# A change to a kernel

A Trainium2 kernel in raw Bass. Each change is traced through the code before it is run; then its result is given, and at the end why.

## The inputs

From the reference program:

~~~python
kernel_name = 'mk_gnn_resnorm_d1_gnn_r8_120e50'
_drawn_inputs = setup_inputs
def setup_inputs(seed: int=0):
    np.random.seed(seed)
    _w = jnp.asarray
    def _rec_inputs():
        import jax
        import jax.numpy as jnp
        _gk = jax.random.key(seed)
        x = -0.000202 + 1 * jax.random.normal(jax.random.fold_in(_gk, 1), (6250, 128), jnp.float32)
        src = jax.random.randint(jax.random.fold_in(_gk, 2), (100000,), 0, 6250, jnp.int32)
        dst = jnp.minimum((6250 * jax.random.uniform(jax.random.fold_in(_gk, 3), (100000,)) ** 2.0).astype(jnp.int32), 49999)
        _o = jnp.argsort(dst, stable=True)
        src = src[_o]
        dst = dst[_o]
        edge_attr_128 = -8.16379e-05 + 0.999858 * jax.random.normal(jax.random.fold_in(_gk, 12), (100000, 128), jnp.float32)
        return (x, src, dst, edge_attr_128)
    x, src, dst, edge_attr_128 = _rec_inputs()
    def _L0_gnn_setup():
        import jax, jax.numpy as jnp
        import numpy as np
        N, E, D = (6250, 100000, 128)
        SLOPE = 0.2
        key = jax.random.key(seed)
        ks = jax.random.split(key, 8)
        x = jax.random.normal(ks[0], (N, D), dtype=jnp.float32)
        alpha = jax.random.normal(ks[1], (E, D), dtype=jnp.float32)
        Wl = jax.random.normal(ks[2], (D, D), dtype=jnp.float32) / np.sqrt(D).astype(np.float32)
        bl = jax.random.normal(ks[3], (D,), dtype=jnp.float32) * 0.01
        Wr = jax.random.normal(ks[4], (D, D), dtype=jnp.float32) / np.sqrt(D).astype(np.float32)
        br = jax.random.normal(ks[5], (D,), dtype=jnp.float32) * 0.01
        src = jax.random.randint(ks[6], (E,), 0, N, dtype=jnp.int64)
        dst = jax.random.randint(ks[7], (E,), 0, N, dtype=jnp.int64)
        return {'x': x, 'alpha': alpha, 'Wl': Wl, 'bl': bl, 'Wr': Wr, 'br': br, 'src': src, 'dst': dst}
    _L0_gnn_all = _L0_gnn_setup()
    _L0_gnn_in = {k: v for k, v in _L0_gnn_all.items() if k in ('Wl', 'bl', 'Wr', 'br')}
    del _L0_gnn_all
    return {'x': x, 'src': src, 'dst': dst, 'edge_attr_128': edge_attr_128, 'L0_gnn_Wl': _L0_gnn_in['Wl'], 'L0_gnn_bl': _L0_gnn_in['bl'], 'L0_gnn_Wr': _L0_gnn_in['Wr'], 'L0_gnn_br': _L0_gnn_in['br']}
def setup_inputs(seed=0):
    import zlib
    import numpy as np
    out = dict(_drawn_inputs(seed))
    spreads = {}
    factors = {'L0_gnn_bl': 8.0, 'L0_gnn_br': 8.0}
    for name, (base, spread) in spreads.items():
        noise = np.random.default_rng([zlib.crc32(name.encode()), seed]).standard_normal(out[name].shape)
        drawn = base * np.exp(spread * noise) if base else spread * noise
        out[name] = jnp.asarray(drawn.astype(out[name].dtype))
    for name, factor in factors.items():
        out[name] = (out[name] * factor).astype(out[name].dtype)
    return out
~~~

## The kernel

This version passes the check below. Parts that the changes do not touch are left out, as marked.

~~~python
def build_gnn_layer(nc, x, src, dst, edge_attr, w_left, b_left, w_right, b_right, out):
    from contextlib import ExitStack
    import concourse.bass as bass
    from concourse import mybir
    f32, i32, bf16 = mybir.dt.float32, mybir.dt.int32, mybir.dt.bfloat16
    ALU = mybir.AluOpType
    ACT = mybir.ActivationFunctionType
    EngineType = mybir.EngineType
    P = 128
    N, D = x.shape
    E = src.shape[0]
    BLOCKS = -(-N // P)
    ROWS_LAST = N - (BLOCKS - 1) * P
    WIDE = 4
    CHUNKS = -(-E // (8 * P)) * 8
    SHORT = CHUNKS * P - E
    CR, SR = CHUNKS // 8, SHORT // 8
    SPLIT = SHORT * (P - 1)
    PAIRS = CHUNKS + BLOCKS - 1
# ... lines 20 to 32 stand in the diff
    TINY = 1.0e-15
    FAR = 16384.0
    CW = 2 * P + 1
# ... lines 36 to 41 stand in the diff
    READY = [(CH * (c + 1) + CHUNKS - 2) // WIDE for c in range(CH)]
    assert D == P and SHORT % 8 == 0 and PAIRS % 8 == 0 and BLOCKS % CH == 0
    assert CR <= P and PR <= P and ROWS_LAST < P and SPLIT + (CHUNKS - SHORT) * P == E
    rows_dram = nc.dram_tensor("gather_rows", [N, ROW], f32, kind="Internal").ap()
    chunk_dram = nc.dram_tensor("chunk_rows", [CHUNKS, CW], i32, kind="Internal").ap()
    line_dram = nc.dram_tensor("step_lines", [STEPS, 5 * GE], bf16, kind="Internal").ap()
    ctx = ExitStack()
    with ctx:
        def sb(name, shape, dt=f32):
            return ctx.enter_context(nc.sbuf_tensor(name, shape, dt))
        def pb(name, shape=(P, 512), dt=f32):
# ... lines 53 to 67 stand in the diff
        nodeT = sb("nodeT", [P, P], bf16)
# ... lines 69 to 75 stand in the diff
        z = sb("z", [P, GE])
        gap = sb("gap", [P, 2])
        factor = sb("factor", [P, 2])
        had = sb("had", [P, 2, 1])
        ex = sb("ex", [P, 2, 2, WIDE, D])
        step_t = sb("step_t", [P, STEPS * 4], i32)
# ... lines 82 to 108 stand in the diff
        step_f = sb("step_f", [PR, 4, 2, 4])
        step_i = sb("step_i", [PR, 4, 2, 4], i32)
        stats = sb("stats", [P, CH, 6])
        mv = sb("mv", [P, 2, CH, 2])
        logs = sb("logs", [P, 2, CH])
# ... lines 114 to 120 stand in the diff
        iota_i = xg_f[:, 0:PAIRS].bitcast(i32)
# ... lines 122 to 132 stand in the diff
        halves = lambda a: a.rearrange("p (s j) e -> p s (j e)", s=2)
        y = attr_f[:, 0:2 * CH * D].rearrange("p (c b d) -> p c b d", c=2, b=CH)
# ... lines 135 to 141 left out
        ps_left = [ps_sT, ps_u[0]]
        ps_right = [ps_u[1][:, :], ps_q[:, :], ps_w[:, 0, :], ps_w[:, 1, :]]
        ps_wT = ps_q
        ps_count = ps_w
        ps_col = ps_w[:, 1, 400:408]
# ... lines 147 to 160 stand in the diff
        line_in = [sem(f"line_in{i}") for i in range(LINES)]
        edge_in = [sem(f"edge_in{i}") for i in range(EDGES)]
        rows_in = [sem(f"rows_in{i}") for i in range(SLOTS)]
        q_ps = sem("q_ps"); qT_ps = sem("qT_ps"); oh_ok = sem("oh_ok"); ohT_ok = sem("ohT_ok")
        u_ps = sem("u_ps"); v_ok = sem("v_ok"); s_ok = sem("s_ok"); sT_ps = sem("sT_ps")
        F_ok = sem("F_ok"); B_ok = sem("B_ok"); z_ok = sem("z_ok"); gap_ok = sem("gap_ok"); fixed = sem("fixed"); had_ok = sem("had_ok")
# ... lines 167 to 173 stand in the diff
              .rearrange("p (b d) -> p b d", b=CH) for c in range(CH)]
        SURE = "the tables are counted on the chip from dst, whose values are nodes"
        def regs(engine, at, tops):
            loaded = nc.values_load_multi_w_load_instructions(
                at, engines=[engine], min_val=0, max_val=max(tops), skip_runtime_bounds_check_because=SURE)[1]
            return [nc.s_assert_within(a, min_val=0, max_val=b, skip_runtime_bounds_check_because=SURE)
                    for a, b in zip(loaded, tops)]
        LAST = (SPARE, BLOCKS * P, P, BLOCKS * P)
        def has(k):
            return 0 <= k < STEPS
        block = ctx.enter_context(nc.Block())
# ... lines 185 to 191 stand in the diff
                b0, b1 = c * CH, min((c + 1) * CH, BLOCKS - 1)
                if c == CH - 1:
                    sp.wait_ge(c_set, 1)
                    sp.dma_start(x_all[0:ROWS_LAST, BLOCKS - 1, :], x[(BLOCKS - 1) * P:N, :])\
# ... lines 196 to 221 stand in the diff
                if k >= ATTRS:
                    sp.wait_ge(v_ok, k - ATTRS + 1)
                for i in range(WIDE):
                    sp.dma_start(attr[:, k % ATTRS, i, :], edge_attr[bass.ds(first[i], P), :])\
# ... lines 226 to 255 left out
            for c in range(CH):
                b0, b1 = c * CH, min((c + 1) * CH, BLOCKS - 1)
                sp.wait_ge(msg_ok, STEPS - SLOTS + 1 + c)
                if c == CH - 1:
                    sp.dma_start(xf[c][0:ROWS_LAST, CH - 1, :], x[(BLOCKS - 1) * P:N, :]).then_inc(xf_in[c], 16)
                sp.dma_start(xf[c][:, 0:b1 - b0, :],
                             x[b0 * P:b1 * P, :].rearrange("(b p) d -> p b d", p=P)).then_inc(xf_in[c], 16)
# ... lines 263 to 268 stand in the diff
                sp.dma_start(out[b0 * P:b1 * P, :].rearrange("(b p) d -> p b d", p=P),
                             y[:, c % 2, 0:b1 - b0, :]).then_inc(out_s[c % 2], 16)
            sp.wait_ge(out_s[0], 16 * 5)
            sp.wait_ge(out_s[1], 16 * 3)
        @block.gpsimd
        def _(pool):
# ... lines 275 to 287 left out
            G = nc.gpsimd
# ... lines 289 to 295 left out
            for j, source in ((1, n2), (2, iota_n)):
                after(G.tensor_scalar(n_part[:, :], source[:, :], ident[:, j:j + 1], None, ALU.mult))
                after(G.tensor_tensor(total[:, :], total[:, :], n_part[:, :], ALU.add))
# ... lines 299 to 305 stand in the diff
                pool.indirect_dma_start(
                    out=pair_i[:, t, :], out_offset=None, in_=chunk_dram,
# ... lines 308 to 314 stand in the diff
                if k == 5:
                    pool.wait_ge(lines_out, 16)
# ... lines 317 to 320 left out
                for i in range(WIDE):
                    pool.indirect_dma_start(
# ... lines 323 to 334 stand in the diff
            pe.wait_ge(c_set, 1)
            pe.wait_ge(w_in_s, 32)
            for h in range(2):
                nc.tensor.transpose(ps_wT[:, h * D:(h + 1) * D], w_in[:, h, :], ident[:, :]).then_inc(wT_ps, 1)
            def flip(q):
# ... lines 340 to 344 left out
                for b in blocks:
                    last = nc.tensor.transpose(ps_x[q % 2][:, (b % QUAD) * P:(b % QUAD + 1) * P],
                                               x_all[:, b, :], ident[:, :])
                last.then_inc(xT_ps, 1)
            def left(q):
                pe.wait_ge(xT_sb, q + 1)
                if q >= 2:
# ... lines 352 to 376 stand in the diff
                last.then_inc(t_ps, 1)
            flip(0)
            flip(1)
            pe.wait_ge(wT_sb, 1)
            for q in range(QUADS):
# ... lines 382 to 384 left out
                if q in (1, 2):
                    for j in range(0, 4) if q == 1 else range(4, 8):
                        pe.wait_ge(hits_ok, j + 1)
                        for t in range(8):
                            last = nc.tensor.matmul(ps_col[0:PR, t:t + 1], hits[:, j, t * PR:(t + 1) * PR], ones_b[0:CR, 0:1],
                                                    start=(j == 0 and t == 0), stop=(j == 7), skip_group_check=True)
# ... lines 391 to 407 stand in the diff
            pe.wait_ge(c_set, 2)
            def opening(c):
                pe.wait_ge(xf_in[c], 16 + 16 * (c == CH - 1))
                if c == 0:
                    pe.wait_ge(v_ok, STEPS)
                if c == 1:
                    pe.wait_ge(z_ok, STEPS)
                    pe.wait_ge(oh_ok, STEPS)
                if c == 2:
                    pe.wait_ge(msg_ok, STEPS)
                if c == 3:
# ... lines 419 to 426 stand in the diff
                    at, place = numbers[0:4], numbers[4:8]
                if has(k + 1):
# ... lines 429 to 431 left out
                    for i in range(WIDE):
                        last = nc.tensor.transpose(ps_sT[:, i * P:(i + 1) * P], s[:, (k + 1) % 2, i, :], ident[:, :])
                    last.then_inc(sT_ps, 1)
                if has(k + 4):
# ... lines 436 to 441 left out
                    nc.tensor.matmul(ps_q[:, :], nodeT[:, :], edge[:, j, :], start=True, stop=True).then_inc(qT_ps, 1)
                if has(k + 3):
                    u, j = ps_u[(k + 3) % 2], (k + 3) % SLOTS
# ... lines 445 to 458 stand in the diff
                    if k >= 1:
                        pe.wait_ge(msg_ok, k)
                    for i in range(WIDE):
                        last = nc.tensor.transpose(ps_z[:, i * D:(i + 1) * D], z[:, i * P:(i + 1) * P], ident[:, :])
                    last.then_inc(z_ps, 1)
                if has(k + 1):
# ... lines 465 to 468 left out
                    for i in range(WIDE):
                        last = nc.tensor.matmul(ps_q[:, i * P:(i + 1) * P], edge[:, j, i * P:(i + 1) * P], node[:, :],
                                                start=(i == 0), stop=(i == WIDE - 1), skip_group_check=True)
# ... lines 472 to 478 stand in the diff
                        pe.wait_ge(kept, k - 1)
                    for c in range(2):
                        for i in range(WIDE):
                            columns = ps_w[:, c, 0:P] if i == 0 else ps_w[:, c, bass.ds(place[i], P)]
# ... lines 483 to 502 stand in the diff
                act.dma_start(dst_rows[r0:r1, :, 0:P - 1], bass.AP(dst.tensor, 8 * r0 * (P - 1) - 1,
                                                                  [[8 * (P - 1), r1 - r0], [P - 1, 8], [1, P - 1]]))\
                    .then_inc(p_in, 16)
# ... lines 506 to 514 left out
            def turned(q):
                n = min(QUAD, BLOCKS - q * QUAD)
                act.wait_ge(xT_ps, q + 1)
# ... lines 518 to 567 stand in the diff
                    act.wait_ge(qT_ps, k + 5)
# ... lines 569 to 572 left out
                if has(k - 2):
                    new, at = left_over[k - 2]
                    act.wait_ge(rest_ok, k - 1)
                    nc.scalar.activation(acc[:, :, bass.ds(new, P)], ps_w[:, :, bass.ds(at, P)], ACT.Copy).then_inc(kept, 1)
                if has(k):
# ... lines 578 to 585 left out
                    nc.scalar.activation(gap[:, k % 2:k % 2 + 1], B[:, (k - 1) % 3, GE - 1:GE], ACT.Relu,
                                         bias=B[:, k % 3, 0:1], scale=-1.0).then_inc(gap_ok, 1)
# ... lines 588 to 633 left out
            for c in range(CH):
                act.wait_ge(var_ok, c + 1)
                if c >= 2:
                    act.wait_ge(shift_ok, c - 1)
                nc.scalar.activation(logs[:, c % 2, :], mv[:, c % 2, :, 1], ACT.Ln, bias=eps[:, 0:1]).then_inc(logs_ok, 1)
# ... lines 639 to 650 stand in the diff
        @block.vector
        def _(dve):
            n_dv = [0]
            def chained(ins):
                n_dv[0] += 1
                ins.then_inc(dv, 1)
                dve.wait_ge(dv, n_dv[0])
# ... lines 658 to 664 left out
            V.memset(line[:, :, GE:GE + 2], 0.0).then_inc(const_ok, 1)
            dve.wait_ge(const_ok, 1)
            dve.wait_ge(c_iota, 2)
# ... lines 668 to 716 stand in the diff
            V.tensor_copy(chunk_at[:, :], chunk).then_inc(at_ok, 1)
            V.tensor_tensor(row(5), eight_f[0:PR, :], chunk, ALU.subtract)
            V.tensor_scalar(row(6), chunk, float(SHORT), None, ALU.min)
# ... lines 720 to 722 left out
            V.scalar_tensor_tensor(out=step_f[:, 0, :, :], in0=two(chunk), scalar=float(P), in1=two(row(6)),
                                   op0=ALU.mult, op1=ALU.subtract)
            V.tensor_copy(step_f[:, 1, :, :], two(row(5)))
# ... lines 726 to 735 stand in the diff
            V.memset(B[:, 2, GE - 1:GE], -BIG).then_inc(edge_ok, 1)
            dve.wait_ge(pair_in, 128)
            V.tensor_copy(src_f, pair_i[:, :, 0:P]).then_inc(srcf_ok, 1)
# ... lines 739 to 765 left out
            V.tensor_tensor(sq, halves(rel2), halves(rel2), ALU.mult).then_inc(sq_ok, 1)
# ... lines 767 to 772 stand in the diff
                dve.wait_ge(rows_out[q], 16)
            V.memset(acc[:, :, SPARE:SPARE + 4], 0.0).then_inc(spare_ok, 1)
            dve.wait_ge(spare_ok, 1)
            def body(k):
# ... lines 777 to 804 left out
                if has(k + 2):
# ... lines 806 to 810 left out
                    V.tensor_tensor(v[:, :], ps_u[(k + 2) % 2][:, :], attr[:, j, :, :].rearrange("p i d -> p (i d)"),
                                    ALU.mult).then_inc(v_ok, 1)
            for k in range(-2, STEPS + 1):
# ... lines 814 to 836 stand in the diff
                    dve.wait_ge(var_ok, c)
# ... lines 838 to 845 stand in the diff
                if c >= 2:
                    dve.wait_ge(logs_ok, c - 1)
                    dve.wait_ge(shift_ok, c - 1)
# ... lines 849 to 855 stand in the diff
    import concourse.bacc as bacc
# ... lines 857 to 868 left out
~~~

## The check

Each version is built for the chip and then run in the instruction-level simulator with its race detector on. The run must end, and the outputs must be finite and agree with the reference within bounds. A version can fail by a data race, a semaphore race, a deadlock, NaN or inf, wrong values, a read of memory that it has not written, or a refusal by the build. The simulator fills memory that was never written with NaN and refuses most reads of bytes that still belong to an earlier tile.

## Change 1, to the kernel above

~~~diff
--- before.py
+++ after.py
@@ -20,13 +20,12 @@
     STEPS = PAIRS // WIDE
     PR = PAIRS // 8
     GE = WIDE * P
-    ROW = D + 3 * D // 2
+    ROW = 2 * D
     SLOTS = 8
     ATTRS = 5
     LINES = 5
     EDGES = 8
     FIRST = 6
-    RING = 6
     BIG = 1.0e38
     SLOPE = 0.2
     EPS = 1.0e-5
@@ -36,6 +35,8 @@
     CH = 7
     QUAD = 4
     EARLY = 5
+    SHARED = 8
+    MOST = 4
     QUADS = -(-BLOCKS // QUAD)
     ACC = (BLOCKS + WIDE - 1) * P
     SPARE = ACC
@@ -53,15 +54,13 @@
             return ctx.enter_context(nc.psum_tensor(name, list(shape), dt))
         def sem(name):
             return ctx.enter_context(nc.semaphore(name))
-        right = sb("right", [P, BLOCKS, D])
-        recip = right[:, :, :].rearrange("p b d -> p (b d)")
-        xT_all = right[:, :, :]
+        right = sb("right", [P, BLOCKS, 3, D], bf16)
+        right_f = right[:, :, :, :].rearrange("p b h d -> p (b h d)")
+        recip = right_f[:, 0:2 * BLOCKS * D].bitcast(f32)
+        xT_all = right_f[:, BLOCKS * D:3 * BLOCKS * D].bitcast(f32).rearrange("p (b d) -> p b d", b=BLOCKS)
         acc = sb("acc", [P, 2, ACC + 4])
-        acc_f = acc[:, :, :].rearrange("p c n -> p (c n)")
-        x_all = acc_f[:, 0:BLOCKS * D].rearrange("p (b d) -> p b d", b=BLOCKS)
-        ring = acc_f[:, BLOCKS * D:BLOCKS * D + RING * QUAD * (ROW - D)].rearrange("p (r b d) -> p r b d", r=RING, b=QUAD)
-        ring_h = acc_f[:, BLOCKS * D:BLOCKS * D + RING * QUAD * (ROW - D)].bitcast(bf16)\
-            .rearrange("p (r b h d) -> p r b h d", r=RING, b=QUAD, h=3)
+        table = acc[:, :, :].rearrange("p c n -> p (c n)")[:, 0:BLOCKS * ROW].rearrange("p (b c) -> p b c", b=BLOCKS)
+        x_all, left_all = table[:, :, 0:D], table[:, :, D:ROW]
         attr = sb("attr", [P, ATTRS, WIDE, D])
         line = sb("line", [P, LINES, GE + 2], bf16)
         edge = sb("edge", [P, EDGES, GE], bf16)
@@ -69,7 +68,7 @@
         xg = sb("xg", [P, SLOTS, WIDE, ROW])
         srcT = sb("srcT", [P, PAIRS], i32)
         onehot = sb("onehot", [P, 3, WIDE, P])
-        onehotT = sb("onehotT", [P, 2, WIDE * P])
+        onehotT = sb("onehotT", [P, 2, WIDE * P], bf16)
         v = sb("v", [P, WIDE * D])
         s = sb("s", [P, 2, WIDE, D])
         B = sb("B", [P, 3, GE])
@@ -82,27 +81,24 @@
         step_pe = sb("step_pe", [33, STEPS + 4, 8], i32)
         ident = sb("ident", [P, P])
         minus = sb("minus", [P, P])
-        ident_b = sb("ident_b", [P, P], bf16)
+        minus_b = sb("minus_b", [P, P], bf16)
         ones = sb("ones", [P, 1])
-        ones_b = sb("ones_b", [P, P], bf16)
+        ones_b = sb("ones_b", [P, 1], bf16)
         iota_n = sb("iota_n", [P, P])
         iota_p = sb("iota_p", [P, P], i32)
         node = sb("node", [P, P], bf16)
         n2 = sb("n2", [P, P])
         total = sb("total", [P, P])
         n_part = sb("n_part", [P, P])
-        whole = sb("whole", [3, P])
         node_h = sb("node_h", [P, P], bf16)
         node_c = sb("node_c", [P, 1])
-        bias3 = sb("bias3", [3, QUAD, D], bf16)
         eight_i = sb("eight_i", [P, 8], i32)
         eight_f = sb("eight_f", [P, 8])
-        bias = sb("bias", [3, 2, D])
-        both = sb("both", [3, D])
+        bias = sb("bias", [P, 2, D])
+        both = sb("both", [P, 1, D])
         none = sb("none", [1, 1], i32)
         eps = sb("eps", [P, 1])
         tiny = sb("tiny", [P, 1])
-        both_h = sb("both_h", [3, D], bf16)
         chunk_at = sb("chunk_at", [PR, 8], i32)
         small = sb("small", [PR, 16, 8])
         small_i = sb("small_i", [PR, 4, 8], i32)
@@ -114,7 +110,6 @@
         rstd = sb("rstd", [P, 2, CH])
         shift = sb("shift", [P, 2, CH])
         flat = lambda a: a.rearrange("p s i d -> p (s i d)")
-        rems = [v, z]
         w_in = flat(ex[:, 0, :, :, :])[:, 0:2 * D].rearrange("p (h d) -> p h d", h=2)
         wT = flat(ex[:, 1, :, :, :])[:, 0:2 * D]
         attr_f, xg_f = flat(attr[:, :, :, :]), flat(xg[:, :, :, :])
@@ -122,11 +117,11 @@
         iota_f = xg_f[:, 1024:1024 + PAIRS]
         hits = xg_f[0:CR, 3072:3072 + 4 * PAIRS].bitcast(bf16).rearrange("p (j k) -> p j k", j=8)
         pair_i = attr_f[0:PR, 0:8 * CW].bitcast(i32).rearrange("p (t c) -> p t c", t=8)
-        dst_f = xg_f[0:PR, 9216:10240].rearrange("p (t e) -> p t e", t=8)
-        dst_rows = xg_f[0:CR, 7680:8704].bitcast(i32).rearrange("p (j e) -> p j e", j=8)
+        dst_f = flat(ex[:, 0, :, :, :])[0:PR, :].rearrange("p (t e) -> p t e", t=8)
+        dst_rows = xg_f[0:CR, 6656:7680].bitcast(i32).rearrange("p (j e) -> p j e", j=8)
         prev_dst = dst_rows[:, :, 0]
-        src_f = xg_f[0:PR, 6656:7680].rearrange("p (t e) -> p t e", t=8)
-        lines = xg_f[0:PR, 6656:6656 + 5 * GE].bitcast(bf16).rearrange("p (s h e) -> p s h e", s=2, h=5)
+        src_f = xg_f[0:PR, 2048:3072].rearrange("p (t e) -> p t e", t=8)
+        lines = xg_f[0:PR, 5120:5120 + 5 * GE].bitcast(bf16).rearrange("p (s h e) -> p s h e", s=2, h=5)
         diff = onehot[0:PR, 0:2, :, :].rearrange("p a i n -> p (a i) n")
         rel2 = B[0:PR, 0:2, :].rearrange("p a e -> p (a e)").rearrange("p (t e) -> p t e", t=8)
         sq = s[0:PR, :, :, :].rearrange("p a i d -> p a (i d)")
@@ -147,14 +142,14 @@
         ps_t = [ps_z, ps_F]
         ps_y = [(ps_u[0][:, :], ps_u[1][:, :]), (ps_sT[:, :], ps_q[:, :]),
                 (ps_z[:, :], ps_F[:, :]), (ps_w[:, 0, :], ps_w[:, 1, :])]
-        c_set = sem("c_set"); c_id = sem("c_id"); c_iota = sem("c_iota"); c_done = sem("c_done"); node_ok = sem("node_ok"); p_in = sem("p_in"); x_out = sem("x_out"); none_ok = sem("none_ok")
+        c_set = sem("c_set"); c_id = sem("c_id"); c_iota = sem("c_iota"); c_done = sem("c_done"); node_ok = sem("node_ok"); p_in = sem("p_in"); none_ok = sem("none_ok")
         w_in_s = sem("w_in_s"); b_in_s = sem("b_in_s"); x_in = [sem(f"x_in{i}") for i in range(CH)]
         chunks_out = sem("chunks_out"); hits_ok = sem("hits_ok");
         col_ps = sem("col_ps"); at_ok = sem("at_ok"); pair_in = sem("pair_in"); srcf_ok = sem("srcf_ok")
         rel_ok = sem("rel_ok"); sq_ok = sem("sq_ok"); high_ok = sem("high_ok"); t_ps = sem("t_ps"); src_sb = sem("src_sb"); lines_ok = sem("lines_ok")
         lines_out = sem("lines_out"); step_ok = sem("step_ok"); step_in = sem("step_in")
-        right_ps = sem("right_ps"); r_ok = sem("r_ok"); zero_ok = sem("zero_ok"); wT_ps = sem("wT_ps"); wT_sb = sem("wT_sb")
-        xT_ps = sem("xT_ps"); xT_sb = sem("xT_sb"); h_ps = sem("h_ps"); hi_ok = sem("hi_ok"); left_ok = sem("left_ok"); mid_ok = sem("mid_ok"); lo_ok = sem("lo_ok"); bias_ok = sem("bias_ok"); edge_ok = sem("edge_ok");
+        right_ps = sem("right_ps"); r_ok = sem("r_ok"); rv_ok = sem("rv_ok"); zero_ok = sem("zero_ok"); wT_ps = sem("wT_ps"); wT_sb = sem("wT_sb")
+        xT_ps = sem("xT_ps"); xT_sb = sem("xT_sb"); h_ps = sem("h_ps"); left_ok = sem("left_ok"); high_r = sem("high_r"); mid_ps = sem("mid_ps"); mid_r = sem("mid_r"); low_ps = sem("low_ps"); bias_ok = sem("bias_ok"); edge_ok = sem("edge_ok");
         rows_out = [sem(f"rows_out{i}") for i in range(QUADS)]; dv = sem("dv"); const_ok = sem("const_ok")
         spare_ok = sem("spare_ok")
         attr_in = [sem(f"attr_in{i}") for i in range(ATTRS)]
@@ -167,7 +162,7 @@
         z_ps = sem("z_ps"); e_ok = sem("e_ok"); e2_ok = sem("e2_ok"); factor_ok = sem("factor_ok"); msg_ok = sem("msg_ok")
         sums_ps = sem("sums_ps"); kept = sem("kept"); rest_ok = sem("rest_ok")
         xf_in = [sem(f"xf_in{i}") for i in range(CH)]
-        ratio_ok = sem("ratio_ok"); recip_ok = sem("recip_ok"); near_ok = sem("near_ok"); log_ok = sem("log_ok"); half_ok = sem("half_ok"); num_ok = sem("num_ok"); o_ps = sem("o_ps"); shift_ok = sem("shift_ok")
+        ratio_ok = sem("ratio_ok"); recip_ok = sem("recip_ok"); near_ok = sem("near_ok"); log_ok = sem("log_ok"); late_ok = sem("late_ok"); two_ok = sem("two_ok"); yv_ok = sem("yv_ok"); o_ps = sem("o_ps"); shift_ok = sem("shift_ok")
         stats_ok = sem("stats_ok"); rstd_ok = sem("rstd_ok"); y_ok = sem("y_ok"); var_ok = sem("var_ok"); logs_ok = sem("logs_ok")
         out_s = [sem("out_s0"), sem("out_s1")]
         xf = [xg[:, c, :, :].rearrange("p i d -> p (i d)")[:, 0:CH * D]
@@ -185,7 +180,7 @@
         @block.sync
         def _(sp):
             for h, b_in in ((0, b_left), (1, b_right)):
-                sp.dma_start(bias[:, h, :], b_in.rearrange("(a n) -> a n", a=1).broadcast_to([3, D])).then_inc(b_in_s, 16)
+                sp.dma_start(bias[:, h, :], b_in.rearrange("(a n) -> a n", a=1).broadcast_to([P, D])).then_inc(b_in_s, 16)
             sp.dma_start(w_in[:, 0, :], w_left).then_inc(w_in_s, 16)
             sp.dma_start(w_in[:, 1, :], w_right).then_inc(w_in_s, 16)
             for c in range(CH):
@@ -196,26 +191,33 @@
                         .then_inc(x_in[c], 16)
                 sp.dma_start(x_all[:, b0:b1, :],
                              x[b0 * P:b1 * P, :].rearrange("(b p) d -> p b d", p=P)).then_inc(x_in[c], 16)
+                if c == 1:
+                    sp.dma_start(chunk_dram[0:SHORT, 0:P], bass.AP(src.tensor, 0, [[P - 1, SHORT], [1, P]])).then_inc(chunks_out, 16)
+                    sp.dma_start(chunk_dram[SHORT:CHUNKS, 0:P], src[SPLIT:E].rearrange("(c e) -> c e", e=P)).then_inc(chunks_out, 16)
+                    sp.dma_start(chunk_dram[1:SHORT, P:CW], bass.AP(dst.tensor, P - 2, [[P - 1, SHORT - 1], [1, P + 1]]))\
+                        .then_inc(chunks_out, 16)
+                    sp.dma_start(chunk_dram[SHORT:CHUNKS, P:CW], bass.AP(dst.tensor, SPLIT - 1, [[P, CHUNKS - SHORT], [1, P + 1]]))\
+                        .then_inc(chunks_out, 16)
+                    sp.dma_start(chunk_dram[0:1, P + 1:CW], dst[0:P].rearrange("(a e) -> a e", a=1)).then_inc(chunks_out, 16)
+                    sp.wait_ge(none_ok, 1)
+                    sp.dma_start(chunk_dram[0:1, P:P + 1], none[:, :]).then_inc(chunks_out, 16)
             last128 = (BLOCKS - 1) * P
-            sp.dma_start(chunk_dram[0:SHORT, 0:P], bass.AP(src.tensor, 0, [[P - 1, SHORT], [1, P]])).then_inc(chunks_out, 16)
-            sp.dma_start(chunk_dram[SHORT:CHUNKS, 0:P], src[SPLIT:E].rearrange("(c e) -> c e", e=P)).then_inc(chunks_out, 16)
-            sp.dma_start(chunk_dram[1:SHORT, P:CW], bass.AP(dst.tensor, P - 2, [[P - 1, SHORT - 1], [1, P + 1]]))\
-                .then_inc(chunks_out, 16)
-            sp.dma_start(chunk_dram[SHORT:CHUNKS, P:CW], bass.AP(dst.tensor, SPLIT - 1, [[P, CHUNKS - SHORT], [1, P + 1]]))\
-                .then_inc(chunks_out, 16)
-            sp.dma_start(chunk_dram[0:1, P + 1:CW], dst[0:P].rearrange("(a e) -> a e", a=1)).then_inc(chunks_out, 16)
-            sp.wait_ge(none_ok, 1)
-            sp.dma_start(chunk_dram[0:1, P:P + 1], none[:, :]).then_inc(chunks_out, 16)
             for q in range(QUADS):
-                sp.wait_ge(lo_ok, q + 1)
+                sp.wait_ge(left_ok, q + 1)
                 b0, b1 = q * QUAD, min((q + 1) * QUAD, BLOCKS - 1)
                 if q == QUADS - 1:
-                    sp.dma_start(rows_dram[last128:N, D:ROW], ring[0:ROWS_LAST, q % RING, 0, :]).then_inc(rows_out[q], 16)
+                    sp.dma_start(rows_dram[last128:N, :], table[0:ROWS_LAST, BLOCKS - 1, :]).then_inc(rows_out[q], 16)
                 else:
-                    sp.dma_start(rows_dram[b0 * P:b1 * P, D:ROW].rearrange("(b p) d -> p b d", p=P),
-                                 ring[:, q % RING, :, :]).then_inc(rows_out[q], 16)
-                sp.dma_start(rows_dram[b0 * P:min((q + 1) * QUAD * P, N), 0:D], x[b0 * P:min((q + 1) * QUAD * P, N), :])\
-                    .then_inc(x_out, 16)
+                    sp.dma_start(rows_dram[b0 * P:b1 * P, :].rearrange("(b p) c -> p b c", p=P),
+                                 table[:, b0:b1, :]).then_inc(rows_out[q], 16)
+            sp.wait_ge(step_ok, 1)
+            for i, row in ((0, 0), (3, 96)):
+                sp.dma_start(step_t[row:row + 1, :].rearrange("a (p c) -> a p c", p=PR),
+                             step_i[:, i, :, :].rearrange("p s c -> p (s c)")).then_inc(step_in, 16)
+            sp.wait_ge(zero_ok, 1)
+            sp.dma_start(step_pe[32:33, 0:STEPS, 0:4].rearrange("a (p s) c -> a p s c", s=2), step_i[:, 1, :, :]).then_inc(step_in, 16)
+            sp.dma_start(step_pe[32:33, 4:STEPS + 4, 4:8].rearrange("a (p s) c -> a p s c", s=2), step_i[:, 2, :, :])\
+                .then_inc(step_in, 16)
             sp.wait_ge(step_in, 64)
             def attr_of(k):
                 first = regs(EngineType.SP, step_t[0:1, 4 * k:4 * k + 4], (E - P,) * 4)
@@ -263,6 +265,7 @@
             for c in range(CH):
                 b0, b1 = c * CH, min((c + 1) * CH, BLOCKS - 1)
                 sp.wait_ge(y_ok, c + 1)
+                sp.wait_ge(yv_ok, c + 1)
                 if c == CH - 1:
                     sp.dma_start(out[(BLOCKS - 1) * P:N, :], y[0:ROWS_LAST, c % 2, CH - 1, :])\
                         .then_inc(out_s[c % 2], 16)
@@ -299,7 +302,8 @@
             after(G.tensor_tensor(node_c[:, :], ident[:, 3:4], ident[:, 4:5], ALU.add))
             G.tensor_scalar(nodeT[:, :], total[:, :], node_c[:, 0:1], None, ALU.add).then_inc(node_ok, 1)
             G.tensor_scalar(node[:, :], total[:, :], node_c[:, 0:1], ident[:, 5:6], ALU.add, ALU.add).then_inc(node_ok, 1)
-            G.tensor_copy(ident_b[:, :], ident[:, :]).then_inc(node_ok, 1)
+            pool.wait_ge(c_set, 2)
+            G.tensor_copy(minus_b[:, :], minus[:, :]).then_inc(node_ok, 1)
             pool.wait_ge(chunks_out, 96)
             pool.wait_ge(at_ok, 1)
             for t in range(8):
@@ -308,7 +312,6 @@
                     in_offset=bass.IndirectOffsetOnAxis(ap=chunk_at[:, t:t + 1], axis=0),
                 ).then_inc(pair_in, 16)
             pool.wait_ge(src_sb, 2)
-            pool.wait_ge(x_out, 16 * QUADS)
             for q in range(QUADS):
                 pool.wait_ge(rows_out[q], 16)
             for k in range(STEPS):
@@ -323,12 +326,16 @@
                         out=xg[:, k % SLOTS, i, :], out_offset=None, in_=rows_dram,
                         in_offset=bass.IndirectOffsetOnAxis(ap=srcT[:, k * WIDE + i:k * WIDE + i + 1], axis=0),
                     ).then_inc(rows_in[k % SLOTS], 16)
-            for c in range(EARLY):
+            for c in range(CH):
                 cols = slice(c * CH * P, (c + 1) * CH * P)
                 pool.wait_ge(recip_ok, c + 1)
-                nc.gpsimd.tensor_tensor(acc[:, 1, cols], acc[:, 1, cols], recip[:, cols], ALU.mult)
-                nc.gpsimd.tensor_tensor(acc[:, 0, cols], acc[:, 0, cols], recip[:, cols], ALU.mult)\
-                    .then_inc(near_ok, 1)
+                G.tensor_tensor(acc[:, 1, cols], acc[:, 1, cols], recip[:, cols], ALU.mult).then_inc(near_ok, 1)
+                G.tensor_tensor(acc[:, 0, cols], acc[:, 0, cols], recip[:, cols], ALU.mult).then_inc(near_ok, 1)
+                if c < EARLY:
+                    pool.wait_ge(near_ok, 2 * c + 2)
+                    G.tensor_scalar(acc[:, 0, cols], acc[:, 0, cols], -2.0, None, ALU.add).then_inc(two_ok, 1)
+                    pool.wait_ge(two_ok, c + 1)
+                    G.tensor_tensor(acc[:, 1, cols], acc[:, 1, cols], acc[:, 0, cols], ALU.mult).then_inc(ratio_ok, 1)
         @block.tensor
         def _(pe):
             pe.wait_ge(c_id, 2)
@@ -352,25 +359,38 @@
                     pe.wait_ge(left_ok, q - 1)
                 n = min(QUAD, BLOCKS - q * QUAD)
                 for i in range(n):
-                    nc.tensor.matmul(ps_left[q % 2][:, i * D:(i + 1) * D], xT_all[:, q * QUAD + i, :],
-                                     wT[:, 0:D], start=(i == 0), stop=False, skip_group_check=True)
-                if q == 0:
-                    pe.wait_ge(bias_ok, 1)
-                    pe.wait_ge(const_ok, 1)
-                nc.tensor.matmul(ps_left[q % 2][:, 0:n * D], ones_b[0:3, :], bias3[:, 0:n, :],
-                                 start=False, stop=True, skip_group_check=True).then_inc(h_ps, 1)
+                    last = nc.tensor.matmul(ps_left[q % 2][:, i * D:(i + 1) * D], xT_all[:, q * QUAD + i, :],
+                                            wT[:, 0:D], start=(i == 0), stop=(i == n - 1), skip_group_check=True)
+                last.then_inc(h_ps, 1)
             def right_of(q):
                 if q == 1:
                     pe.wait_ge(wT_sb, 1)
                 if q == 3:
                     pe.wait_ge(at_ok, 1)
-                if q >= 4:
+                if 4 <= q < 4 + SHARED:
                     pe.wait_ge(r_ok, q - 3)
+                if q >= 4 + SHARED:
+                    pe.wait_ge(rv_ok, q - 3 - SHARED)
                 n = min(QUAD, BLOCKS - q * QUAD)
                 for i in range(n):
                     last = nc.tensor.matmul(ps_right[q % 4][:, i * D:(i + 1) * D], xT_all[:, q * QUAD + i, :],
-                                            wT[:, D:2 * D], start=(i == 0), stop=(i == n - 1), skip_group_check=True)
+                                            wT[:, D:2 * D], start=(i == 0), stop=False, skip_group_check=True)
                 last.then_inc(right_ps, 1)
+            def less(q, h):
+                if h == 0:
+                    pe.wait_ge(high_r, q + 1)
+                else:
+                    pe.wait_ge(mid_r, q + 1)
+                n = min(QUAD, BLOCKS - q * QUAD)
+                nc.tensor.matmul(ps_right[q % 4][:, 0:n * D], minus_b[:, :], right[:, q * QUAD:q * QUAD + n, h, :],
+                                 start=False, stop=(h == 1), skip_group_check=True).then_inc(mid_ps if h == 0 else low_ps, 1)
+            def rights(t):
+                if t < QUADS:
+                    right_of(t)
+                if 0 <= t - 1 < QUADS:
+                    less(t - 1, 0)
+                if 0 <= t - 2 < QUADS:
+                    less(t - 2, 1)
             def across(tile, t0, bank):
                 for t in range(4):
                     last = nc.tensor.transpose(bank[:, t * PR:(t + 1) * PR], tile[:, t0 + t, :], ident[0:PR, 0:PR])
@@ -391,17 +411,18 @@
                     if q == 2:
                         last.then_inc(col_ps, 1)
             pe.wait_ge(xT_sb, QUADS)
-            for q in range(4):
-                right_of(q)
+            pe.wait_ge(node_ok, 3)
+            rights(0)
+            rights(1)
             pe.wait_ge(srcf_ok, 1)
             across(src_f, 0, ps_t[0])
             across(src_f, 4, ps_t[1])
-            for q in range(4, QUADS):
-                right_of(q)
-            pe.wait_ge(lo_ok, QUADS)
-            pe.wait_ge(r_ok, QUADS)
+            for t in range(2, QUADS + 2):
+                rights(t)
+            pe.wait_ge(left_ok, QUADS)
+            pe.wait_ge(r_ok, SHARED)
+            pe.wait_ge(rv_ok, QUADS - SHARED)
             pe.wait_ge(edge_ok, 1)
-            pe.wait_ge(node_ok, 3)
             pe.wait_ge(src_sb, 2)
             pe.wait_ge(spare_ok, 1)
             pe.wait_ge(step_in, 64)
@@ -419,8 +440,20 @@
                     pe.wait_ge(kept, STEPS)
                 if c >= 4:
                     pe.wait_ge(y_ok, c - 3)
+                    pe.wait_ge(yv_ok, c - 3)
                 for bank, b0, n in zip(ps_y[c % 4], (0, QUAD), (QUAD, CH - QUAD)):
                     nc.tensor.matmul(bank[:, 0:n * D], ident[:, :], xf[c][:, b0:b0 + n, :], start=True, stop=False)
+            def products(c):
+                if c < EARLY:
+                    pe.wait_ge(ratio_ok, c + 1)
+                else:
+                    pe.wait_ge(late_ok, c - EARLY + 1)
+                for bank, b0, n in zip(ps_y[c % 4], (0, QUAD), (QUAD, CH - QUAD)):
+                    for i in range(n):
+                        at = (c * CH + b0 + i) * P
+                        last = nc.tensor.matmul(bank[:, i * D:(i + 1) * D], acc[:, 1, at:at + P],
+                                                minus[:, :], start=False, stop=(i == n - 1))
+                last.then_inc(o_ps, 1)
             def body(k):
                 if has(k + 3) or has(k - 1):
                     numbers = regs(EngineType.PE, step_pe[32:33, k + 3, :], (BLOCKS - 1,) * 4 + ((WIDE - 1) * P,) * 4)
@@ -445,14 +478,13 @@
                     if k >= -1:
                         pe.wait_ge(v_ok, k + 2)
                     pe.wait_ge(rows_in[j], 64 * ((k + 3) // SLOTS + 1))
-                    rows = xg[:, j, :, D:ROW].bitcast(bf16)
-                    for h in range(3):
-                        nc.tensor.matmul(u[:, :], ident_b[:, :], rows[:, :, h * D:(h + 1) * D], start=(h == 0), stop=False)
+                    nc.tensor.matmul(u[:, :], ident[:, :], xg[:, j, :, D:ROW], start=True, stop=False)
                     pe.wait_ge(ohT_ok, k + 4)
                     for i in range(WIDE):
-                        last = nc.tensor.matmul(u[:, i * D:(i + 1) * D], onehotT[:, (k + 3) % 2, i * P:(i + 1) * P],
-                                                right[:, bass.ds(at[i], 1), :].rearrange("p a d -> p (a d)"),
-                                                start=False, stop=(i == WIDE - 1))
+                        for h in range(3):
+                            last = nc.tensor.matmul(u[:, i * D:(i + 1) * D], onehotT[:, (k + 3) % 2, i * P:(i + 1) * P],
+                                                    right[:, bass.ds(at[i], 1), h, :].rearrange("p a d -> p (a d)"),
+                                                    start=False, stop=(i == WIDE - 1 and h == 2))
                     last.then_inc(u_ps, 1)
                 if has(k):
                     pe.wait_ge(z_ok, k + 1)
@@ -472,7 +504,8 @@
                     last.then_inc(q_ps, 1)
                 if has(k - 1):
                     if k == STEPS:
-                        opening(0)
+                        opening(1)
+                        products(0)
                     pe.wait_ge(oh_ok, k)
                     pe.wait_ge(msg_ok, k)
                     if k >= 2:
@@ -483,20 +516,18 @@
                             last = nc.tensor.matmul(columns, ex[:, (k - 1) % 2, c, i, :], onehot[:, (k - 1) % 3, i, :],
                                                     start=(i == 0), stop=(i == WIDE - 1), skip_group_check=True)
                     last.then_inc(sums_ps, 1)
+                    if k == STEPS - 2:
+                        opening(0)
             for k in range(-4, STEPS + 1):
                 body(k)
-            for c in range(CH):
-                if c + 1 < CH and c + 1 < 4:
-                    opening(c + 1)
-                if c >= 4:
-                    opening(c)
-                pe.wait_ge(ratio_ok, c + 1)
-                for bank, b0, n in zip(ps_y[c % 4], (0, QUAD), (QUAD, CH - QUAD)):
-                    for i in range(n):
-                        at = (c * CH + b0 + i) * P
-                        last = nc.tensor.matmul(bank[:, i * D:(i + 1) * D], acc[:, 1, at:at + P],
-                                                minus[:, :], start=False, stop=(i == n - 1))
-                last.then_inc(o_ps, 1)
+            opening(2)
+            products(1)
+            products(2)
+            opening(3)
+            products(3)
+            for c in range(4, CH):
+                opening(c)
+                products(c)
         @block.scalar
         def _(act):
             for r0, r1 in ((1, 33), (33, SR)):
@@ -518,50 +549,36 @@
                 nc.scalar.activation(xT_all[:, q * QUAD:q * QUAD + n, :],
                                      ps_x[q % 2][:, 0:n * P].rearrange("p (i n) -> p i n", i=n),
                                      ACT.Copy).then_inc(xT_sb, 1)
-            def right_copy(q):
+            def piece(q, h):
                 n = min(QUAD, BLOCKS - q * QUAD)
-                act.wait_ge(right_ps, q + 1)
-                nc.scalar.activation(right[:, q * QUAD:q * QUAD + n, :],
-                                     ps_right[q % 4][:, 0:n * D].rearrange("p (i d) -> p i d", i=n), ACT.Copy).then_inc(r_ok, 1)
-            def high(q):
-                n = min(QUAD, BLOCKS - q * QUAD)
-                act.wait_ge(h_ps, q + 1)
-                if q >= RING:
-                    act.wait_ge(rows_out[q - RING], 16)
-                nc.scalar.activation(ring_h[:, q % RING, 0:n, 0, :],
-                                     ps_left[q % 2][:, 0:n * D].rearrange("p (i d) -> p i d", i=n), ACT.Copy).then_inc(hi_ok, 1)
-            def mid(q):
-                n = min(QUAD, BLOCKS - q * QUAD)
-                act.wait_ge(left_ok, q + 1)
-                nc.scalar.activation(ring_h[:, q % RING, 0:n, 1, :], rems[q % 2][:, 0:n * D].rearrange("p (i d) -> p i d", i=n),
-                                     ACT.Copy).then_inc(mid_ok, 1)
+                if h == 0:
+                    act.wait_ge(right_ps, q + 1)
+                elif h == 1:
+                    act.wait_ge(mid_ps, q + 1)
+                else:
+                    act.wait_ge(low_ps, q + 1)
+                nc.scalar.activation(right[:, q * QUAD:q * QUAD + n, h, :],
+                                     ps_right[q % 4][:, 0:n * D].rearrange("p (i d) -> p i d", i=n), ACT.Copy)\
+                    .then_inc((high_r, mid_r, r_ok)[h], 1)
+            def pieces(t):
+                if t < QUADS:
+                    piece(t, 0)
+                if 0 <= t - 1 < QUADS:
+                    piece(t - 1, 1)
+                if 0 <= t - 2 < SHARED:
+                    piece(t - 2, 2)
             turned(0)
             turned(1)
-            for q in range(QUADS):
-                high(q)
-                if q + 2 < QUADS:
-                    turned(q + 2)
-                if q >= 1:
-                    mid(q - 1)
-            mid(QUADS - 1)
-            for q in range(6):
-                right_copy(q)
-            act.wait_ge(step_ok, 1)
-            act.wait_ge(zero_ok, 1)
-            for i, row in ((0, 0), (3, 96)):
-                act.dma_start(step_t[row:row + 1, :].rearrange("a (p c) -> a p c", p=PR),
-                              step_i[:, i, :, :].rearrange("p s c -> p (s c)")).then_inc(step_in, 16)
-            act.dma_start(step_pe[32:33, 0:STEPS, 0:4].rearrange("a (p s) c -> a p s c", s=2), step_i[:, 1, :, :]).then_inc(step_in, 16)
-            act.dma_start(step_pe[32:33, 4:STEPS + 4, 4:8].rearrange("a (p s) c -> a p s c", s=2), step_i[:, 2, :, :])\
-                .then_inc(step_in, 16)
-            for q in range(6, 8):
-                right_copy(q)
+            for q in range(2, QUADS):
+                turned(q)
+            for t in range(6):
+                pieces(t)
             act.wait_ge(rel_ok, 1)
             nc.scalar.activation(lines[:, :, 1, :], halves(rel2), ACT.Copy, scale=-2.0).then_inc(high_ok, 1)
             act.wait_ge(sq_ok, 1)
             nc.scalar.activation(lines[:, :, 2, :], sq, ACT.Copy).then_inc(high_ok, 1)
-            for q in range(8, QUADS):
-                right_copy(q)
+            for t in range(6, QUADS + 1):
+                pieces(t)
             left_over = {}
             def body(k):
                 if has(k + 4):
@@ -639,12 +656,13 @@
                 act.wait_ge(logs_ok, c + 1)
                 if c >= 2:
                     act.wait_ge(y_ok, c - 1)
+                    act.wait_ge(yv_ok, c - 1)
                 nc.scalar.activation(rstd[:, c % 2, :], logs[:, c % 2, :], ACT.Exp, scale=-0.5).then_inc(rstd_ok, 1)
                 act.wait_ge(rstd_ok, c + 1)
                 act.wait_ge(shift_ok, c + 1)
                 if c >= 2:
                     act.wait_ge(out_s[c % 2], 16 * (c // 2))
-                for b in range(CH):
+                for b in range(MOST):
                     last = nc.scalar.activation(y[:, c % 2, b, :], ps_y[c % 4][b // QUAD][:, (b % QUAD) * D:(b % QUAD + 1) * D],
                                                 ACT.Identity, bias=shift[:, c % 2, b:b + 1], scale=rstd[:, c % 2, b:b + 1])
                 last.then_inc(y_ok, 1)
@@ -668,49 +686,28 @@
             V.tensor_copy(eight_f[:, :], eight_i[:, :])
             chained(V.tensor_copy(iota_f, iota_i))
             dve.wait_ge(b_in_s, 32)
-            dve.wait_ge(c_id, 2)
-            chained(V.tensor_tensor(both[:, :], bias[:, 0, :], bias[:, 1, :], ALU.add))
-            chained(V.tensor_copy(both_h[:, :], both[:, :]))
-            chained(V.tensor_scalar(whole[:, :], both_h[:, :], ident[0:3, 0:1], None, ALU.mult))
-            for j in (1, 2):
-                chained(V.tensor_tensor(both[:, :], both[:, :], both_h[:, :], ALU.subtract))
-                chained(V.tensor_copy(both_h[:, :], both[:, :]))
-                chained(V.scalar_tensor_tensor(out=whole[:, :], in0=both_h[:, :], scalar=ident[0:3, j:j + 1], in1=whole[:, :],
-                                               op0=ALU.mult, op1=ALU.add))
-            V.tensor_copy(bias3[:, :, :], whole[:, None, :].broadcast_to([3, QUAD, D])).then_inc(bias_ok, 1)
-            V.memset(edge[:, :, :], 1.0)
-            V.memset(step_pe[32:33, 0:4, 4:8], 0)
-            V.memset(step_pe[32:33, STEPS:STEPS + 4, 0:4], 0).then_inc(zero_ok, 1)
+            V.tensor_tensor(both[:, 0, :], bias[:, 0, :], bias[:, 1, :], ALU.add).then_inc(bias_ok, 1)
             def block_of(dest, i_tile, source, parts):
                 chained(V.tensor_scalar(i_tile[0:parts, 0, :], source, 0, None, ALU.max))
                 chained(V.tensor_scalar(i_tile[0:parts, 1, :], i_tile[0:parts, 0, :], 7, None, ALU.arith_shift_right))
                 chained(V.tensor_copy(dest, i_tile[0:parts, 1, :]))
             row = lambda i: small[:, i, :]
-            def rest(q):
+            def left(q):
                 n = min(QUAD, BLOCKS - q * QUAD)
-                dve.wait_ge(hi_ok, q + 1)
-                if q >= 2:
-                    dve.wait_ge(lo_ok, q - 1)
-                V.tensor_tensor(rems[q % 2][:, 0:n * D].rearrange("p (i d) -> p i d", i=n),
-                                ps_left[q % 2][:, 0:n * D].rearrange("p (i d) -> p i d", i=n),
-                                ring_h[:, q % RING, 0:n, 0, :], ALU.subtract).then_inc(left_ok, 1)
-            def low(q):
-                n = min(QUAD, BLOCKS - q * QUAD)
-                dve.wait_ge(mid_ok, q + 1)
-                V.tensor_tensor(ring_h[:, q % RING, 0:n, 2, :], rems[q % 2][:, 0:n * D].rearrange("p (i d) -> p i d", i=n),
-                                ring_h[:, q % RING, 0:n, 1, :], ALU.subtract).then_inc(lo_ok, 1)
+                dve.wait_ge(h_ps, q + 1)
+                if q == 0:
+                    dve.wait_ge(bias_ok, 1)
+                V.tensor_tensor(left_all[:, q * QUAD:q * QUAD + n, :], ps_left[q % 2][:, 0:n * D].rearrange("p (i d) -> p i d", i=n),
+                                both[:, :, :].broadcast_to([P, n, D]), ALU.add).then_inc(left_ok, 1)
             dve.wait_ge(p_in, 80)
             block_of(small[0:CR, 0, :], small_i, prev_dst, CR)
             chained(V.tensor_tensor(small[0:CR, 1, :], eight_f[0:CR, :], small[0:CR, 0, :], ALU.add))
             for j in range(8):
                 V.tensor_scalar(hits[:, j, :], iota_f[0:CR, :], small[0:CR, 1, j:j + 1], None, ALU.is_ge)\
                     .then_inc(hits_ok, 1)
-                if j == 3:
-                    rest(0)
-            rest(1)
-            low(0)
-            rest(2)
-            low(1)
+                if j in (3, 6):
+                    left(j // 4)
+            left(2)
             chunk, first128, own = row(2), row(3), row(4)
             dve.wait_ge(col_ps, 1)
             chained(V.tensor_scalar(chunk, ps_col[0:PR, :], -1.0, None, ALU.add))
@@ -726,10 +723,12 @@
             V.tensor_tensor(step_f[:, 2, :, :], two(first128), two(first128)[:, :, 0:1].broadcast_to([PR, 2, 4]),
                             ALU.subtract)
             V.tensor_scalar(step_f[:, 3, :, 3], two(first128)[:, :, 0], float(P), None, ALU.add)
-            for q in range(3, QUADS + 1):
-                if q < QUADS:
-                    rest(q)
-                low(q - 1)
+            for q in range(3, QUADS):
+                left(q)
+                if q == 5:
+                    V.memset(edge[:, :, :], 1.0)
+                    V.memset(step_pe[32:33, 0:4, 4:8], 0)
+                    V.memset(step_pe[32:33, STEPS:STEPS + 4, 0:4], 0).then_inc(zero_ok, 1)
             chained(V.memset(lines[:, :, 4, :], 0.0))
             V.tensor_copy(lines[:, :, 4, :].rearrange("p s (j e) -> p s j e", j=4)[:, :, :, P - 1], two(row(7))).then_inc(lines_ok, 1)
             V.memset(stats[:, :, :], 0.0).then_inc(lines_ok, 1)
@@ -767,6 +766,11 @@
             V.tensor_scalar(lines[:, :, 0, :], halves(diff), -BIG, None, ALU.mult).then_inc(lines_ok, 1)
             dve.wait_ge(high_ok, 2)
             V.tensor_tensor(lines[:, :, 3, :], sq, lines[:, :, 2, :], ALU.subtract).then_inc(lines_ok, 1)
+            for q in range(SHARED, QUADS):
+                n = min(QUAD, BLOCKS - q * QUAD)
+                dve.wait_ge(low_ps, q + 1)
+                V.tensor_copy(right[:, q * QUAD:q * QUAD + n, 2, :], ps_right[q % 4][:, 0:n * D].rearrange("p (i d) -> p i d", i=n))\
+                    .then_inc(rv_ok, 1)
             dve.wait_ge(edge_ok, 1)
             dve.wait_ge(step_in, 64)
             for q in range(QUADS):
@@ -814,23 +818,24 @@
                 body(k)
             def ratio(c):
                 cols = slice(c * CH * P, (c + 1) * CH * P)
-                if c < EARLY:
-                    dve.wait_ge(near_ok, c + 1)
-                else:
-                    dve.wait_ge(recip_ok, c + 1)
-                    V.tensor_tensor(acc[:, 0, cols], acc[:, 0, cols], recip[:, cols], ALU.mult)
-                    V.tensor_tensor(acc[:, 1, cols], acc[:, 1, cols], recip[:, cols], ALU.mult).then_inc(num_ok, 1)
-                    dve.wait_ge(num_ok, c - EARLY + 1)
+                dve.wait_ge(near_ok, 2 * c + 2)
                 V.scalar_tensor_tensor(out=acc[:, 1, cols], in0=acc[:, 0, cols], scalar=-2.0, in1=acc[:, 1, cols],
-                                       op0=ALU.add, op1=ALU.mult).then_inc(ratio_ok, 1)
+                                       op0=ALU.add, op1=ALU.mult).then_inc(late_ok, 1)
             def shifted(c):
                 dve.wait_ge(rstd_ok, c + 1)
                 if c >= 2:
                     dve.wait_ge(y_ok, c - 1)
+                    dve.wait_ge(yv_ok, c - 1)
                 V.scalar_tensor_tensor(out=shift[:, c % 2, :], in0=mv[:, c % 2, :, 0], scalar=-1.0,
                                        in1=rstd[:, c % 2, :], op0=ALU.mult, op1=ALU.mult).then_inc(shift_ok, 1)
-            ratio(0)
-            ratio(1)
+            def some(c):
+                dve.wait_ge(shift_ok, c + 1)
+                if c >= 2:
+                    dve.wait_ge(out_s[c % 2], 16 * (c // 2))
+                for b in range(MOST, CH):
+                    last = V.tensor_scalar(y[:, c % 2, b, :], ps_y[c % 4][b // QUAD][:, (b % QUAD) * D:(b % QUAD + 1) * D],
+                                           rstd[:, c % 2, b:b + 1], shift[:, c % 2, b:b + 1], ALU.mult, ALU.add)
+                last.then_inc(yv_ok, 1)
             for c in range(CH):
                 dve.wait_ge(o_ps, c + 1)
                 if c >= 1:
@@ -838,8 +843,8 @@
                 for b in range(CH):
                     last = V.bn_stats(stats[:, b, :], ps_y[c % 4][b // QUAD][:, (b % QUAD) * D:(b % QUAD + 1) * D])
                 last.then_inc(stats_ok, 1)
-                if c + 2 < CH:
-                    ratio(c + 2)
+                if c in (1, 2):
+                    ratio(c + 4)
                 if c >= 1:
                     shifted(c - 1)
                 dve.wait_ge(stats_ok, c + 1)
@@ -849,7 +854,10 @@
                 for b in range(CH):
                     last = V.bn_aggr(mv[:, c % 2, b, :], stats[:, b, :])
                 last.then_inc(var_ok, 1)
+                if c >= 1:
+                    some(c - 1)
             shifted(CH - 1)
+            some(CH - 1)
 _OUTS = [((6250, 128), "float32")]
 def kernel(x, src, dst, edge_attr_128, L0_gnn_Wl, L0_gnn_bl, L0_gnn_Wr, L0_gnn_br):
     import numpy as np
~~~

### Trace

1. Hunks in order.
- Constants: ROW goes from 320 to 256; RING is removed; SHARED=8, MOST=4.
- `right` becomes bf16 [P,49,3,128]. In bf16 elements `recip` is 0:12544 and `xT_all` is 6272:18816. `table`, `x_all` and `left_all` alias `acc`.
- `onehotT` becomes bf16; `minus_b` replaces `ident_b`; `ones_b` is [P,1]; `bias` and `both` span P partitions.
- `dst_f` moves into `ex[:,0]`; `dst_rows`, `src_f` and `lines` move inside `xg_f`.
- New semaphores: rv_ok, high_r, mid_ps, mid_r, low_ps, late_ok, two_ok, yv_ok.
- SP: chunk DMAs at c==1, `table` stores, step DMAs taken over from ACT, a yv_ok wait.
- Pool: `minus_b` copy, x_out wait removed, ratio work.
- PE: `left` without bias, `less`/`rights`, `products`, new `u` matmuls, `opening(0)` at k==STEPS-2, `opening(1)` and `products(0)` at k==STEPS.
- ACT: `piece`/`pieces`, y for b<4.
- DVE: `left`, memsets moved, low pieces for q>=8, `ratio`, `some`.

2. Numbers. BLOCKS=49, QUADS=13, CHUNKS=784, PAIRS=832, STEPS=208, PR=104, CR=98, ACC=6656. `table` needs 12544 floats of 13320. Per partition `right` grows 12544 bytes, `xg` shrinks 8192, `onehotT` shrinks 2048 and `bias3` 1024. The growth is small. The x load now has a strided destination inside `table`; its last dimension stays contiguous.

3. Do pieces in `right` overwrite `xT_all` before it is read? Block b of `right` covers [384b, 384b+384). Block b' of xT covers [6272+256b', +256). `piece(q,0)` waits right_ps q+1, so blocks up to 4q+3 have been read. Its blocks end at 1536(q+1). The first unread xT element is 6272+1024(q+1). At q=0: 1536 against 7296. At q=11: 18432 against 18560. At q=12 everything has been read. All `left` matmuls precede `right_of(0)` on PE, and the Trainium skill, "PSUM — Partial Sum Buffer", states that matmuls complete in program order. `pe.wait_ge(xT_sb, QUADS)` orders ACT's xT writes before these.

4. The `rights`/`pieces` chain. `rights(t)` issues right_of(t), less(t-1,0) after high_r t, and less(t-2,1) after mid_r t-1. ACT mirrors it with right_ps, mid_ps and low_ps. Bank q%4 alternates strictly between PE write and ACT read. right_of(4) waits r_ok 1, and q=11 waits r_ok 8, reached by piece(7,2) at t=9. q=12 waits rv_ok 1, the DVE copy of q=8, which needs low_ps 9 from rights(10). ACT runs t up to 13, giving piece(12,1), which rights(14) needs. Final counts are r_ok 8 and rv_ok 5, matching the waits. The banks are distinct, and `start=(i == 0)` clears only its own bank, so `less` accumulates on set bits.

5. Deadlock around `srcf_ok`, rel_ok and high_ok? PE waits srcf_ok after rights(1). DVE gives it after pair_in, which needs chunks_out 96 and at_ok; neither depends on rights. ACT waits rel_ok after pieces(5), which needs rights up to 5 only. The DVE low copies follow `dve.wait_ge(high_ok, 2)`, and ACT continues past it, so low_ps 9 arrives. SP stores need left_ok 13, which DVE gives before `pair_in`. The step DMAs add four increments to 64. No cycle appears in the printed lines.

6. `left_all` and `table`. DVE order is left(0) at j=3, left(1) at j=6 (6//4=1), left(2), then 3..12, so left_ok counts q+1. PE reuses the bank after `left_ok, q - 1`. The store of quad q reads x columns too: x_in precedes flip, turned, PE left, h_ps and left_ok. Block 48 is stored for 106 rows. `acc` spare memset follows the rows_out waits. `bias_ok` orders `both` on the same engine.

7. Moved aliases in `xg_f` (8192 floats). The ranges are iota 0:832 and 1024:1856, src_f 2048:3072, hits 3072:6400, dst_rows 6656:7680, lines 5120:7680. `lines` now overlaps hits and dst_rows. The first `lines` write, the DVE memset, follows `dve.wait_ge(col_ps, 1)`, which follows all PE reads of hits. The dst_rows read was `chained`. ACT writes `lines` after rel_ok from DVE, later still. Gather slot 5 (5120:6144) waits `lines_out` at k==5. Slots 2 to 4 follow `src_sb, 2`. `dst_f` overlaps `w_in`, whose PE reads ended before wT_sb, which precedes every h_ps seen by DVE. The writer of `dst_f` is left out.

8. Main loop operands. The `u` matmul pairs fp32 `ident` with fp32 `xg`, and bf16 `onehotT` with bf16 `right`. Three bf16 pieces sum to the fp32 value, and one-hot entries are exact. The `onehotT` writer is left out. `minus_b` is copied after `c_set, 2`, and `node_ok, 3` precedes `less`. The moved `edge` memset precedes `lines_ok` on DVE and zero_ok reaches SP.

9. Pool tail. near_ok gains 2 per c. The `-2` step waits 2c+2, and the product waits two_ok c+1, so each dependent Pool pair has a wait. The DVE `ratio(5)` and `ratio(6)` wait 12 and 14 and give late_ok 1 and 2. They run at c=1 and c=2, needing only o_ps 2 and 3, before products(5) asks.

10. `opening(0)` at k=206: is v_ok 208 reachable, and are ps_u banks free? The last `u` is written at k=204. DVE gives v(207) in body(205), which needs nothing from PE after the opening point in the printed lines. xf_in[0] needs msg_ok 201. With v_ok 208 both banks have been read.

11. `opening(1)` at k=208, before the last sums. It waits z_ok 208 and oh_ok 208, the waits written for ps_sT and ps_q; the sums wait oh_ok 208 anyway. The last PE writes of ps_sT and ps_q are at k=206. `products(0)` waits ratio_ok 1, which needs recip_ok 1. READY[0]=(7+782)//4=197, and in the passing code Pool already acts on early chunks, but the ACT lines that raise recip_ok are left out. If they fire near step 197 inside the ACT body, nothing depends on the final sums. `recip` overwrites `right`, still read until k=204. Before the change the alias covered the same chunk's blocks (recip 0:896 floats, blocks 0..6). Now chunk c covers bf16 up to 1792(c+1), blocks below 4.67(c+1), a lower set than before, so a value overwritten is one of blocks already finished. Those `right` reads use a register offset, and the ordering lines are left out.

12. Tail of y. ACT reads bank 0 (b<4) and DVE `some` reads bank 1 (b=4..6), after var_ok and the bn_stats reads. `some(c)` waits shift_ok c+1, which follows rstd_ok c+1. The out_s wait `16 * (c // 2)` meets one DMA in flight per parity, since the next store waits y_ok and yv_ok. Rewrites of rstd, shift and the banks all wait yv_ok. opening(4) needs yv_ok 1 from some(0) in iteration c=1, which needs o_ps 2 only. Both pointer scalars are fp32.

13. No certain fault appears. The riskiest new accesses are the `right` pieces over `xT_all`, closed by `act.wait_ge(right_ps, q + 1)` with a margin of at least 128 elements at q=11, and the early `products(0)`, which rests partly on omitted lines. The forecast is a pass, with a race or deadlock in the omitted parts as the remaining risk.

Verdict before the run: it passes the check (chance of passing: 66 in 100).

### Result

The version passed the check. It also gave the right result on a Trainium2 chip.

## Why change 1 passed

A near version failed with a data race:

~~~text
PsumBankConflict: PSUM bank conflict (core 0): Activation READ(ps_u1) and the earlier DVE READ(ps_u1) both use PSUM bank 1, partitions 0-31, and nothing orders them: the earlier instruction is DVE instruction #1367 and engine Activation is only synchronized with DVE instructions through #1358.
[cut]
~~~

From that version to this one:

~~~diff
--- before.py
+++ after.py
@@ -37,5 +37,5 @@
     EARLY = 5
     SHARED = 8
-    MOST = 5
+    MOST = 4
     QUADS = -(-BLOCKS // QUAD)
     ACC = (BLOCKS + WIDE - 1) * P
~~~

The tail splits each chunk's seven `y` blocks between ACT (`range(MOST)`) and DVE (`range(MOST, CH)`). Both wait `shift_ok, c + 1`, and no wait orders their reads against each other. The bank is `ps_y[c % 4][b // QUAD]`. With `MOST = 4`, equal to `QUAD`, ACT reads b=0..3 in the first bank and `some` reads b=4..6 in the second, so they never share one.

The rule comes from the Trainium skill, "PSUM — Partial Sum Buffer": two engines in one bank and quadrant at once collide, reads against reads and disjoint columns included. The message agrees.

With `MOST = 5`, ACT's b=4 and DVE's b=5, 6 all fall in the second bank, which is `ps_u[1]` when c % 4 is 0, the ps_u1 of the message. Instruction #1358 is likely `shifted` and #1367 likely the b=6 read of `some`: seven `bn_aggr` and two reads span those nine instructions. On a chip that version risks an error and wrong reads (not run).

Before the change ACT read all seven blocks, and DVE's `bn_stats` reads were ordered ahead through `var_ok` and `shift_ok`.

The trace in hindsight. Step 12 decided it: "ACT reads bank 0 (b<4) and DVE `some` reads bank 1". It did not name the collision rule or `MOST` equalling `QUAD`, and step 13 left this place out of its riskiest accesses.

Step 4, "alternates strictly between PE write and ACT read", is false for q=8..12: DVE makes the third read, after `low_ps`. Step 12, "needs o_ps 2 only", is false: `some(0)` also stands behind `near_ok` 12 in `ratio(5)` and `rstd_ok` 1. Step 9, "needing only o_ps 2 and 3", is false for the same reason: besides the `near_ok` waits that the step names, `ratio(6)` comes after `shifted(0)` on DVE and so needs `rstd_ok` 1.

Steps 7, 8, 10 and 11 rested on left-out lines: the `dst_f` and `onehotT` writers, the DVE body, `recip_ok`. The simulator found no race or deadlock there, and the chip run gave the right result.

To carry over. When a change divides the reads of a PSUM result between ScalarE and VectorE with no wait between them, compute the bank of every index on each side and check that the split point falls on a bank boundary. Disjoint columns of one bank and quadrant are not enough, even for two reads.
